# A change to a kernel

A Trainium2 kernel in Tile for eight cores. Each change is traced through the code before it is run; then its result is given, and at the end why.

## The inputs

From the reference program:

~~~python
kernel_name = 'mk_decoder_postln_d1_seqx_r4_0e3bf9'
~~~

The reference program's inputs, by name, type and shape, before any split over the cores:

~~~text
x: bfloat16 [8, 112, 512]
ctx_512: bfloat16 [8, 375, 128]
L0_attn_wq_down: bfloat16 [384, 512]
L0_attn_wq_up: bfloat16 [2048, 384]
L0_attn_wq_rope: bfloat16 [1024, 384]
L0_attn_q_norm_w: bfloat16 [384]
L0_attn_wkv_down: bfloat16 [128, 512]
L0_attn_kv_norm_w: bfloat16 [128]
L0_attn_wkv_up: bfloat16 [4096, 128]
L0_attn_wk_rope: bfloat16 [64, 512]
L0_attn_wo: bfloat16 [512, 2048]
L0_xattn_Wq: bfloat16 [512, 512]
L0_xattn_Wkv_expand: bfloat16 [1024, 128]
L0_xattn_Wout: bfloat16 [512, 512]
L0_ffn_gate_w: bfloat16 [512, 16]
L0_ffn_gate_b: bfloat16 [16]
L0_ffn_ew1: bfloat16 [16, 512, 128]
L0_ffn_eb1: bfloat16 [16, 128]
L0_ffn_ew2: bfloat16 [16, 128, 512]
L0_ffn_eb2: bfloat16 [16, 512]
L0_ffn_sw1: bfloat16 [2, 512, 2048]
L0_ffn_sb1: bfloat16 [2, 2048]
L0_ffn_sw2: bfloat16 [2, 2048, 512]
L0_ffn_sb2: bfloat16 [2, 512]
~~~

## The kernel

This version passes the check below. Parts that the changes do not touch are left out, as marked.

~~~python
import contextlib
import math
import ml_dtypes
import numpy as np
import concourse.bass as bass
import concourse.tile as tile
from concourse import mybir
from concourse.libnrt import PhysicalAddress, get_dma_mask_from_physical, logical_to_physical_core_id
BF = mybir.dt.bfloat16
F16 = mybir.dt.float16
F32 = mybir.dt.float32
ACT = mybir.ActivationFunctionType
ALU = mybir.AluOpType
AX = mybir.AxisListType
POOL = mybir.EngineType.Pool
T = 112
D = 512
# ... lines 18 to 20 left out
ARMS = 512
# ... lines 22 to 51 left out
        for two in range(2):
# ... lines 53 to 59 left out
def _peers(arm):
    base = arm.logical - arm.logical % 8
    out = []
    for r in range(8):
        pa = PhysicalAddress.from_phys(logical_to_physical_core_id(base + r, arm.node_id_4, trn_type="TRN2"))
        out.append((pa, get_dma_mask_from_physical(arm.pa.phys, pa.phys)))
    return out
def kernel(tc, ins, outs):
    nc = tc.nc
    out = outs[0]
    I = {k.replace("L0_", ""): v for k, v in ins.items()}
    V, S, P, G = nc.vector, nc.scalar, nc.tensor, nc.gpsimd
# ... lines 72 to 74 left out
    with contextlib.ExitStack() as st:
        pool = st.enter_context(tc.tile_pool(name="sb", bufs=1))
        wk = st.enter_context(tc.tile_pool(name="wk", bufs=2))
# ... lines 78 to 80 left out
        def sb(shape, name, dt=BF):
            return pool.tile(shape, dt, name=name)
        def mm_t():
            return pmm.tile([128, 512], F32, name="mmp", tag="mm")
        def tp_t(dt=BF):
            return ptp.tile([128, 512 if dt == F32 else 1024], dt, name="tpp", tag="tp")
        def tm_t():
            return pmm.tile([128, 1024], BF, name="mmb", tag="mm")
        def acc_t(tag):
            return pac.tile([128, 512], F32, name="acc" + tag, tag="acc" + tag)
        S.preload_act_table_set("natural_log_exp_and_others")
        every = [sb([T, 4, D], f"every{h}") for h in range(2)]
        st.enter_context(tc.manual_schedule(engines=MANUAL))
# ... lines 94 to 96 left out
        wqd = sb([128, 3, 512], "wqd")
        wkd = sb([128, 2, 512], "wkd")
        nwb = sb([T, 512], "nwb")
        ctx = sb([T, 128], "ctx")
        gw = sb([128, 4, 16], "gw")
        gb = sb([T, 16], "gb")
        bia = sb([24, 128], "bia")
        b2 = sb([18, 512], "b2")
        sw1 = [sb([128, 4, 1024], f"sw1_{q}") for q in range(2)]
        sw2 = [sb([128, 8, 512], f"sw2_{q}") for q in range(2)]
        ew1 = sb([128, 8, 512], "ew1")
        ew2 = sb([128, 8, 512], "ew2")
        wkvu = sb([128, 8, 128], "wkvu")
        wqr = sb([128, 2, 384], "wqr")
        wos = sb([128, 4, 512], "wos")
        xwq = sb([128, 4, 128], "xwq")
        xwo = sb([128, 4, 128], "xwo")
        xwkv = sb([128, 2, 128], "xwkv")
        mineC = sb([128, 1280], "mineC", F16)
        scr = sb([1, 2], "scr", F16)
        wqu = sw2[1][:].rearrange("p a b -> p (a b)")[:, 0:1536].rearrange("p (k c) -> p k c", k=4)
        def load_ffn():
            nc.sync.dma_start(scr[:], agC[0:1, 0, 0:2])
            for q in range(2):
                src = I["ffn_sw1"][0, :, q * 1024 : (q + 1) * 1024].rearrange("(p k) h -> p k h", k=4)
                nc.sync.dma_start(sw1[q][:], src)
            for q in range(2):
                src = I["ffn_sw2"][0, q * 1024 : (q + 1) * 1024, :].rearrange("(j p) d -> p j d", p=128)
                nc.sync.dma_start(sw2[q][:], src)
            nc.sync.dma_start(ew1[:], I["ffn_ew1"].rearrange("e (p k) h -> p e (k h)", k=4))
            nc.sync.dma_start(ew2[:], I["ffn_ew2"].rearrange("e p d -> p e d"))
        wrv = I["attn_wk_rope"].rearrange("(i two) c -> two i c", two=2)
# ... lines 129 to 160 stand in the diff
        sinT = rope[:, T : 2 * T]
        cosN = rope[0:T, 2 * T : 2 * T + 32]
        sinN = rope[0:T, 2 * T + 32 : 2 * T + 96]
        warm = wk.tile([128, 512], BF, name="warm", bufs=1)
        V.memset(warm[:], 0.0)
        tp = tp_t(F32)
# ... lines 167 to 173 stand in the diff
            return t
        eps6 = const("eps6", 1e-6)
        eps5 = const("eps5", 1e-5)
        euler = const("euler", math.e)
        lsc = const("lsc", -0.5 * math.log(192.0))
# ... lines 179 to 184 left out
        id16 = sb([128, 128], "id16", F16)
        V.tensor_copy(id16[:], ident)
        a1 = [sb([128, 2, 3, 192], f"a1_{i}", F16) for i in range(4)]
        a2 = [sb([128, 2048], f"a2_{i}", F16) for i in range(4)]
        bo = [sb([128, 2048], f"bo_{i}", F16) for i in range(4)]
        agC = sb([128, 4, 1280], "agC", F16)
        x3 = sb([T, D], "x3")
# ... lines 192 to 194 left out
        a1f = [t[:].rearrange("p c ch f -> p (c ch f)") for t in a1]
# ... lines 196 to 199 left out
        def out_w(s):
            return bo[s][:]
        with tc.collective(
            replica_groups=[list(range(8))],
            shared_outs=[t[:] for t in (*a1[1:], *a2[1:], *bo[1:], agC, x2m, cx, ypm, *every)],
            sems=18,
        ) as cc:
            def piece(arm, src, dst, flip, k):
                pa = _peers(arm)[arm.logical % 8 ^ flip][0]
                return ([src], [bass.Dst(dst, rid=pa.rid, pnc=pa.pnc, write_sem=cc.sems[k].sem)])
            def send(*pieces):
                cc.remote_dma_fused(
                    [bass.RemoteDMATransfer(dma_engine_mask=0xFFFF, pieces=list(pieces), alu_op=bass.HOSTGEN_ALU_COPY)]
                )
            def exchange():
                for arm in tc.SwitchCoreId([POOL], n=ARMS):
                    me = arm.logical % 8
                    def both(src, dsts, k):
                        send(piece(arm, src, dsts[2], 2, k), piece(arm, src, dsts[1], 1, k + 1))
                    def forward(buf, k, j):
                        cc.wait_inc(cc.sems[k], 16, acquire=[buf[2][:]], block_collective=True)
                        flat = [t[:].rearrange("p a b c -> p (a b c)") if len(t.shape) == 4 else t[:] for t in buf[2:]]
                        send(piece(arm, flat[0], flat[1], 1, j))
                    both(a1f[0], a1f, 0)
                    both(a2[0][:], [t[:] for t in a2], 3)
                    forward(a1, 0, 2)
                    forward(a2, 3, 5)
                    both(bo[0][:], [t[:] for t in bo], 6)
                    mine, over = agC[:, me % 4, :], agC[:, (me ^ 2) % 4, :]
                    send(piece(arm, mineC[:], mine, 2, 9), piece(arm, mineC[:], mine, 1, 10), piece(arm, mineC[:], mine, 0, 10))
                    forward(bo, 6, 8)
                    cc.wait_inc(cc.sems[9], 16, acquire=[agC[:]], block_collective=True)
                    send(piece(arm, over, over, 1, 11))
                for i, buf in enumerate((a1, a2, bo)):
                    cc.wait_inc(cc.sems[3 * i + 1], 16, acquire=[buf[1][:]])
                    cc.wait_inc(cc.sems[3 * i + 2], 16, acquire=[buf[3][:]])
                cc.wait_inc(cc.sems[10], 32, acquire=[agC[:]])
                cc.wait_inc(cc.sems[11], 16, acquire=[agC[:]])
            tp = tp_t()
            for k in range(4):
                P.transpose(tp[:, k * T : (k + 1) * T], xs[:, k * 128 : (k + 1) * 128], ident[0:T, 0:T])
            xT = sb([128, 4, T], "xT")
            V.tensor_copy(xT[:].rearrange("p k t -> p (k t)"), tp[:, 0 : 4 * T])
# ... lines 243 to 256 stand in the diff
                P.matmul(ps2[0:T, 0:64], xT[:, k, :], wdT[:, k, 512:576], start=(k == 0), stop=(k == 3))
            tpr = tm_t()
            for i in range(6):
                P.transpose(tpr[:, i * 128 : (i + 1) * 128], wqr[:, i // 3, (i % 3) * 128 : (i % 3 + 1) * 128], ident)
            tv = tpr[:, 0:768].rearrange("p (i f) -> p i f", i=6)
            av = a1[0][:].rearrange("p c ch f -> p (c ch) f")
            junk = sb([T, 512], "junk")
            ss = sb([T, 2], "ss", F32)
            S.activation(junk[:, 0:384], ps[0:T, 0:384], ACT.Square, scale=1.0 / math.sqrt(384.0), accum_out=ss[:, 0:1])
            S.activation(junk[:, 384:512], ps[0:T, 384:512], ACT.Square, scale=1.0 / math.sqrt(128.0), accum_out=ss[:, 1:2])
            V.tensor_copy(av[:, :, 0:128], tv)
            V.tensor_copy(av[:, :, 128:192], tv[:, :, 0:64])
            lg = sb([T, 2], "lg", F32)
            S.activation(lg[:], ss[:], ACT.Ln, bias=eps6[0:T, :])
# ... lines 271 to 282 stand in the diff
            V.scalar_tensor_tensor(kvn[:], ps[0:T, 384:512], rst[:, 1:2], nwb[:, 384:512], ALU.mult, ALU.mult)
# ... lines 284 to 297 stand in the diff
                V.tensor_sub(krr[:, 2 + h, :, h, :], k1[:], krr[:, h, :, h, :])
            maskb = mask.unsqueeze(1).broadcast_to([T, 4, T])
            qaT = sb([128, 16, T], "qaT", F16)
            qhi = sb([128, 8, T], "qhi", F16)
            qlo = sb([128, 8, T], "qlo", F16)
            vv = sb([T, 16, 128], "vv", F16)
            y = acc_t("0")
            tiles = {}
            def f2(ap):
                return ap.rearrange("p a b -> p (a b)")
            def vproj(g):
                ps = mm_t()
                P.matmul(ps[0:T, :], kvcT[:], abs_w(g)[:, 1536:2048], start=True, stop=True)
                (S.copy if g % 2 else V.tensor_copy)(f2(vv[:, 4 * g : 4 * g + 4, :]), ps[0:T, :])
            def q_rope_mm(g):
                ps = mm_t()
                for sw in range(2):
                    for c in range(2):
                        for ch in range(3):
                            P.matmul(
                                ps[:, (2 * sw + c) * T : (2 * sw + c + 1) * T],
                                rope_w(g)[:, c, ch, 64 * sw : 64 * sw + 128],
                                qcT[:, ch, :],
                                start=(ch == 0),
                                stop=(ch == 2),
                            )
                tiles["qr", g] = ps
            def q_rope(g):
                ps = tiles["qr", g]
                t1 = wk.tile([128, 2, T], F32, name="t1")
                t2 = wk.tile([128, 2, T], F32, name="t2")
                V.tensor_mul(t1[:], ps[:, 0 : 2 * T].rearrange("p (c t) -> p c t", c=2), cosT.unsqueeze(1).broadcast_to([128, 2, T]))
                V.tensor_mul(
                    t2[:], ps[:, 2 * T : 4 * T].rearrange("p (c t) -> p c t", c=2), sinT.unsqueeze(1).broadcast_to([128, 2, T])
                )
                V.tensor_add(f2(t1[:]), f2(t1[:]), f2(t2[:]))
                S.copy(f2(qhi[:, 2 * g : 2 * g + 2, :]), f2(t1[:]))
                tiles["t1", g] = t1
            def q_low(g):
                V.tensor_sub(f2(qlo[:, 2 * g : 2 * g + 2, :]), f2(tiles["t1", g][:]), f2(qhi[:, 2 * g : 2 * g + 2, :]))
            def q_abs(g):
                ps = mm_t()
                for j in range(4):
                    for ch in range(3):
                        P.matmul(
                            ps[:, j * T : (j + 1) * T],
                            abs_w(g)[:, ch * 512 + j * 128 : ch * 512 + (j + 1) * 128],
                            qcT[:, ch, :],
                            start=(ch == 0),
                            stop=(ch == 2),
                        )
                S.copy(f2(qaT[:, 4 * g : 4 * g + 4, :]), ps[:, 0 : 4 * T])
            def scores(g):
                ps = mm_t()
                P.matmul(ps[0:T, 0 : 4 * T], ident[0:T, 0:T], maskb, start=True, stop=False)
                for v in range(2):
                    for c in range(2):
                        o = ps[0:T, 2 * c * T : 2 * (c + 1) * T]
                        P.matmul(o, qhi[:, 2 * g + c, :], kpad[:, 2 * v : 2 * v + 2, :], start=False, stop=False)
                for j in range(4):
                    P.matmul(ps[0:T, j * T : (j + 1) * T], qaT[:, 4 * g + j, :], kvcT[:], start=False, stop=False)
                for c in range(2):
# ... lines 360 to 415 stand in the diff
                    for j in range(4):
                        P.transpose(
                            tp[:, hh * 512 + j * 128 : hh * 512 + (j + 1) * 128],
                            wos[:, j, (2 * hf + hh) * 128 : (2 * hf + hh + 1) * 128],
                            ident,
# ... lines 421 to 465 stand in the diff
                for c in range(4):
                    P.matmul(
                        ps[:, c * T : (c + 1) * T],
                        agC[:, c // 2, 1024 + (c % 2) * 128 : 1152 + (c % 2) * 128],
                        ctxT[:],
# ... lines 471 to 532 stand in the diff
            x1T = sb([128, 4, T], "x1T", F16)
            V.tensor_copy(f2(x1T[:]), tp[:, 0 : 4 * T])
            V.tensor_sub(hl1[:, 1, :], x32[:], hl1[:, 0, :])
            qpT = sb([128, 4, T], "qpT", F16)
            busy(idle, 1)
            ps = acc_t("1")
            for c in range(4):
                for k in range(4):
                    P.matmul(
                        ps[:, c * T : (c + 1) * T],
                        agC[:, c, k * 128 : (k + 1) * 128],
                        x1T[:, k, :],
# ... lines 545 to 551 stand in the diff
            for c in range(4):
# ... lines 553 to 566 stand in the diff
                    sh[:],
                    sx[j][0:T, 0 : 4 * T].rearrange("p (j k) -> p j k", j=4),
                    nmx[j][:].unsqueeze(2).broadcast_to([T, 4, T]),
                )
                return sh
            def x_exp(j, sh):
                p = wk.tile([T, 4, T], F16, name=f"px{j}", bufs=1)
                if sh is not None:
                    S.activation(f2(p[:]), f2(sh[:]), ACT.Exp)
# ... lines 576 to 582 stand in the diff
                    P.transpose(tp[0:T, c * T : (c + 1) * T], px[j][:, c, :], id16[0:T, 0:T])
                pT = wk.tile([T, 4, T], F16, name=f"pTx{j}", bufs=1)
                copy(f2(pT[:]), tp[0:T, 0 : 4 * T])
                pTx[j] = pT
            def x_pv(j):
                for c in range(4):
                    h = 4 * c + j
                    P.matmul(po[c // 2][:, h % 8, :], pTx[j][:, c, :], v33[:, h, :], start=True, stop=True)
# ... lines 591 to 624 stand in the diff
                    P.transpose(
                        tp[:, i * T : (i + 1) * T], xon[:, 4 * c : 4 * c + 4, :].rearrange("p h d -> p (h d)"), id16[0:T, 0:T]
                    )
                tps.append(tp)
# ... lines 629 to 637 stand in the diff
            def x2_transposes(e):
                tp = tp_t(F16)
# ... lines 640 to 646 stand in the diff
                send(piece(arm, f2(x2T[:, 0:4, :]), f2(x2m[:]), 1, 12))
            cc.wait_inc(cc.sems[12], 16, acquire=[x2m[:]])
            units = [(0, 0), (0, 4), (0, 8)] + [(1, c) for c in range(0, 24, 4)] + [(0, 12), (0, 16), (0, 20)]
            ys = {}
            hps = {}
            hTs = {}
            def w1(u):
                who, first = units[u]
# ... lines 655 to 662 left out
            def gelu(u):
                who, first = units[u]
                hT = wk.tile([128, 4, T], BF, name="hT", bufs=4)
                for j in range(4):
                    n = first + j
                    S.activation(hT[:, j, :], hps[u][:, j * T : (j + 1) * T], ACT.Gelu, bias=b1[:, n : n + 1])
                if first >= 16:
                    hg = wk.tile([128, 4, T], BF, name="hG", bufs=4)
# ... lines 671 to 688 stand in the diff
            w1(1)
            ps = tp_t(F32)
            for k in range(8):
                P.matmul(ps[0:T, 0:16], x2T[:, k, :], gw[:, k % 4, :], start=(k == 0), stop=(k == 7))
            gelu(0)
            gl = sb([T, 16], "gl", F32)
            V.tensor_add(gl[:], ps[0:T, 0:16], gb[:])
# ... lines 696 to 698 left out
            V.tensor_scalar(ga[:], gl[:], top[:, 0:1], None, ALU.subtract)
            ge = sb([T, 16], "ge", F32)
            G.tensor_tensor(ge[:], euler[0:T, :].broadcast_to([T, 16]), ga[:], ALU.pow)
# ... lines 702 to 709 stand in the diff
            V.tensor_reduce(gs[:], ge[:], AX.X, ALU.add)
            gr = sb([T, 1], "gr", F32)
            V.reciprocal(gr[:], gs[:])
            gm = sb([T, 16], "gm", F32)
            V.tensor_scalar(gm[:], gl[:], top[:, 1:2], gr[:], ALU.is_ge, ALU.mult)
# ... lines 715 to 731 left out
            def combine():
# ... lines 733 to 736 left out
                for arm in tc.SwitchCoreId([POOL], n=ARMS):
                    h = arm.logical % 2
                    send(
                        piece(arm, cT[8 * (1 - h) : 8 * (1 - h) + 8, :], cx[:, 1, :], 1, 13),
                        piece(arm, cT[8 * h : 8 * h + 8, :], cx[:, 0, :], 0, 13),
                    )
# ... lines 743 to 749 stand in the diff
                    bcast(2 * u - 13)
                w1(u)
                gelu(u - 1)
                w2(u - 2)
                if u == 10:
                    half = sb([T, D], "half", F16)
                    V.tensor_copy(half[:], ys[1][0:T, :])
                    for arm in tc.SwitchCoreId([POOL], n=ARMS):
                        send(piece(arm, half[:], ypm[:], 1, 14))
                    cc.wait_inc(cc.sems[14], 16, acquire=[ypm[:]])
            gelu(11)
# ... lines 761 to 769 stand in the diff
                cc.remote_dma_fused(
                    [
                        bass.RemoteDMATransfer(
                            dma_engine_mask=m,
                            srcs=[x3[:]],
                            dsts=[bass.Dst(every[me // 4][:, me % 4, :], rid=pa.rid, pnc=pa.pnc, write_sem=cc.sems[16 + me // 4].sem)],
# ... lines 776 to 779 left out
                if me == 0:
                    for half, inc in ((0, 64), (1, 32)):
                        cc.wait_inc(cc.sems[16 + half], inc, acquire=[every[half][:]])
                        nc.sync.dma_start(out[4 * half : 4 * half + 4].rearrange("r t d -> t r d"), every[half][:])
~~~

## The check

Each version is built for the chip and then run in the instruction-level simulator with its race detector on. The run must end, and the outputs must be finite and agree with the reference within bounds. A version can fail by a data race, a semaphore race, a deadlock, NaN or inf, wrong values, a read of memory that it has not written, or a refusal by the build. The simulator fills memory that was never written with NaN and refuses most reads of bytes that still belong to an earlier tile. Tile gives a tile its slot at its first write; tiles of one tag take their slots in the order in which the code first writes them, while other ready work may be reordered; a deadlock over slots is found when the kernel is built.

## Change 1, to the kernel above

~~~diff
--- before.py
+++ after.py
@@ -129,32 +129,32 @@
         wqv = I["attn_wq_rope"].rearrange("(h hi two) c -> two hi h c", h=2, two=2)
         nc.sync.dma_start(con[:, 0:128], cdram[:, 0:128])
         nc.scalar.dma_start(xs[:], I["x"][0, :, :])
-        nc.sync.dma_start(wkd[:, 0, :], I["attn_wkv_down"][:, :])
-        nc.scalar.dma_start(wkd[0:32, 1, :], wrv[0])
-        nc.sync.dma_start(wqd[:, 0, :], I["attn_wq_down"][0:128, :])
+        nc.sync.dma_start(wqd[:], I["attn_wq_down"].rearrange("(j p) d -> p j d", p=128))
+        nc.scalar.dma_start(wkd[:, 0, :], I["attn_wkv_down"][:, :])
+        nc.sync.dma_start(wkd[0:32, 1, :], wrv[0])
         nc.scalar.dma_start(wkd[32:64, 1, :], wrv[1])
-        for j in range(1, 3):
-            nc.sync.dma_start(wqd[:, j, :], I["attn_wq_down"][128 * j : 128 * j + 128, :])
         for e in range(2):
             nc.sync.dma_start(wqr[64 * e : 64 * e + 64], wqv[e])
+        nc.sync.dma_start(wkvu[:], I["attn_wkv_up"].rearrange("(h p) c -> p h c", p=128))
+        nc.sync.dma_start(nwb[:, 0:384], I["attn_q_norm_w"].rearrange("(o e) -> o e", o=1).broadcast_to([T, 384]))
+        nc.sync.dma_start(nwb[:, 384:512], I["attn_kv_norm_w"].rearrange("(o e) -> o e", o=1).broadcast_to([T, 128]))
         nc.sync.dma_start(rope[0:T, 2 * T :], rdram[0:T, 2 * T :])
         nc.sync.dma_start(wqu, I["attn_wq_up"].rearrange("(h p) c -> p h c", p=128))
-        nc.sync.dma_start(nwb[:, 0:384], I["attn_q_norm_w"].rearrange("(o e) -> o e", o=1).broadcast_to([T, 384]))
-        nc.sync.dma_start(nwb[:, 384:512], I["attn_kv_norm_w"].rearrange("(o e) -> o e", o=1).broadcast_to([T, 128]))
-        nc.sync.dma_start(wkvu[:], I["attn_wkv_up"].rearrange("(h p) c -> p h c", p=128))
         nc.sync.dma_start(rope[:, 0 : 2 * T], rdram[:, 0 : 2 * T])
         nc.sync.dma_start(con[0:T, 128:240], cdram[0:T, 128:240])
-        nc.sync.dma_start(wos[:], I["attn_wo"].rearrange("(j p) c -> p j c", p=128))
-        nc.sync.dma_start(xwq[:], I["xattn_Wq"].rearrange("p (k c) -> p k c", k=4))
-        nc.sync.dma_start(xwkv[:], I["xattn_Wkv_expand"].rearrange("(k p) c -> p k c", p=128))
-        nc.sync.dma_start(xwo[:], I["xattn_Wout"].rearrange("(k p) c -> p k c", p=128))
-        nc.sync.dma_start(ctx[:], I["ctx_512"][0, 0:T, :])
-        nc.sync.dma_start(bia[0:16, :], I["ffn_sb1"].rearrange("s (j p) -> (s j) p", p=128))
-        nc.sync.dma_start(bia[16:24, :], I["ffn_eb1"][:, :])
-        nc.sync.dma_start(gw[:], I["ffn_gate_w"].rearrange("(p k) e -> p k e", k=4))
-        nc.sync.dma_start(gb[:], I["ffn_gate_b"].rearrange("(o e) -> o e", o=1).broadcast_to([T, 16]))
-        nc.sync.dma_start(b2[0:16, :], I["ffn_eb2"][:, :])
-        nc.sync.dma_start(b2[16:18, :], I["ffn_sb2"][:, :])
+        def load_wo():
+            nc.sync.dma_start(wos[:], I["attn_wo"].rearrange("(j p) c -> p j c", p=128))
+        def load_small():
+            nc.sync.dma_start(xwq[:], I["xattn_Wq"].rearrange("p (k c) -> p k c", k=4))
+            nc.sync.dma_start(xwkv[:], I["xattn_Wkv_expand"].rearrange("(k p) c -> p k c", p=128))
+            nc.sync.dma_start(xwo[:], I["xattn_Wout"].rearrange("(k p) c -> p k c", p=128))
+            nc.sync.dma_start(ctx[:], I["ctx_512"][0, 0:T, :])
+            nc.sync.dma_start(bia[0:16, :], I["ffn_sb1"].rearrange("s (j p) -> (s j) p", p=128))
+            nc.sync.dma_start(bia[16:24, :], I["ffn_eb1"][:, :])
+            nc.sync.dma_start(gw[:], I["ffn_gate_w"].rearrange("(p k) e -> p k e", k=4))
+            nc.sync.dma_start(gb[:], I["ffn_gate_b"].rearrange("(o e) -> o e", o=1).broadcast_to([T, 16]))
+            nc.sync.dma_start(b2[0:16, :], I["ffn_eb2"][:, :])
+            nc.sync.dma_start(b2[16:18, :], I["ffn_sb2"][:, :])
         ident = con[:, 0:128]
         mask = con[0:T, 128:240]
         cosT = rope[:, 0:T]
@@ -167,7 +167,7 @@
         def busy(out, n):
             for _ in range(n):
                 P.matmul(out[:, 0:512], warm[:, 0:128], warm[:], start=True, stop=True)
-        busy(tp, 8)
+        busy(tp, 7)
         def const(name, val):
             t = sb([128, 1], name, F32)
             V.memset(t[:], val)
@@ -243,14 +243,14 @@
             wdT = sb([128, 4, 576], "wdT")
             ps = acc_t("0")
             ps2 = acc_t("1")
-            for j in (3, 4, 0, 1, 2):
+            for j in (0, 1, 2, 3, 4):
                 tp = tm_t() if j < 3 else tp_t()
                 n = 64 if j == 4 else 128
                 for k in range(4):
                     src = wqd[:, j, k * 128 : (k + 1) * 128] if j < 3 else wkd[0:n, j - 3, k * 128 : (k + 1) * 128]
                     P.transpose(tp[:, k * 128 : k * 128 + n], src, ident[0:n, 0:n])
                 tv = tp[:, 0:512].rearrange("p (k n) -> p k n", k=4)
-                (S.copy if j in (3, 0) else V.tensor_copy)(wdT[:, :, j * 128 : j * 128 + n], tv[:, :, 0:n])
+                (S.copy if j in (0, 3) else V.tensor_copy)(wdT[:, :, j * 128 : j * 128 + n], tv[:, :, 0:n])
             for k in range(4):
                 P.matmul(ps[0:T, :], xT[:, k, :], wdT[:, k, 0:512], start=(k == 0), stop=(k == 3))
             for k in range(4):
@@ -271,12 +271,6 @@
             rst = sb([T, 2], "rst", F32)
             S.activation(rst[:, 0:1], lg[:, 0:1], ACT.Exp, scale=-0.5, bias=lsc[0:T, :])
             S.activation(rst[:, 1:2], lg[:, 1:2], ACT.Exp, scale=-0.5)
-            k1 = sb([T, 2, 32], "k1", F32)
-            k2 = sb([T, 2, 32], "k2", F32)
-            V.tensor_mul(k1[:], ps2[0:T, 0:64].rearrange("p (two i) -> p two i", two=2), cosN.unsqueeze(1).broadcast_to([T, 2, 32]))
-            V.tensor_mul(k2[:, 0, :], ps2[0:T, 32:64], sinN[:, 0:32])
-            V.tensor_mul(k2[:, 1, :], ps2[0:T, 0:32], sinN[:, 32:64])
-            V.tensor_add(k1[:], k1[:], k2[:])
             qn = sb([T, 384], "qn", F16)
             kvn = sb([T, 128], "kvn", F16)
             V.scalar_tensor_tensor(qn[:], ps[0:T, 0:384], rst[:, 0:1], nwb[:, 0:384], ALU.mult, ALU.mult)
@@ -284,14 +278,32 @@
             qcT = sb([128, 3, T], "qcT", F16)
             kvcT = sb([128, T], "kvcT", F16)
             kpad = sb([128, 4, T], "kpad", F16)
-            busy(acc_t("1"), 4)
+            def absorb(ch, copy):
+                pa = mm_t() if ch < 3 else tm_t()
+                for hh in range(4):
+                    o = pa[:, hh * 128 : hh * 128 + 128]
+                    if ch < 3:
+                        P.matmul(o, wqu[:, hh, ch * 128 : (ch + 1) * 128], wkvu[:, 2 * hh, :], start=True, stop=True)
+                    else:
+                        P.transpose(o, wkvu[:, 2 * hh + 1, :], ident)
+                copy(a2[0][:, ch * 512 : (ch + 1) * 512], pa[:, 0:512])
+            busy(tp_t(F32), 2)
+            absorb(3, S.copy)
             tp = tp_t(F16)
             for j in range(3):
                 P.transpose(tp[:, j * T : (j + 1) * T], qn[:, j * 128 : (j + 1) * 128], id16[0:T, 0:T])
             P.transpose(tp[:, 3 * T : 4 * T], kvn[:], id16[0:T, 0:T])
-            busy(acc_t("1"), 2)
             V.tensor_copy(qcT[:].rearrange("p k t -> p (k t)"), tp[:, 0 : 3 * T])
             S.copy(kvcT[:], tp[:, 3 * T : 4 * T])
+            absorb(0, S.copy)
+            k1 = sb([T, 2, 32], "k1", F32)
+            k2 = sb([T, 2, 32], "k2", F32)
+            V.tensor_mul(k1[:], ps2[0:T, 0:64].rearrange("p (two i) -> p two i", two=2), cosN.unsqueeze(1).broadcast_to([T, 2, 32]))
+            V.tensor_mul(k2[:, 0, :], ps2[0:T, 32:64], sinN[:, 0:32])
+            V.tensor_mul(k2[:, 1, :], ps2[0:T, 0:32], sinN[:, 32:64])
+            V.tensor_add(k1[:], k1[:], k2[:])
+            absorb(1, V.tensor_copy)
+            absorb(2, S.copy)
             for h in range(2):
                 V.tensor_copy(krr[:, h, :, h, :], k1[:])
             for h in range(2):
@@ -360,56 +372,67 @@
                     o = ps[0:T, 2 * c * T : 2 * (c + 1) * T]
                     P.matmul(o, qlo[:, 2 * g + c, :], kpad[:, 0:2, :], start=False, stop=(c == 1))
                 tiles["s", g] = ps
-            def row_max(g):
-                nm = wk.tile([T, 4], F32, name="nm")
+            def part(kind, g, js, shape, dt):
+                if js[0] == 0:
+                    tiles[kind, g] = wk.tile(shape, dt, name=kind)
+                return tiles[kind, g]
+            ALL4 = (0, 1, 2, 3)
+            def row_max(g, js=ALL4):
+                nm = part("nm", g, js, [T, 4], F32)
+                a, n = js[0], len(js)
                 V.tensor_reduce(
-                    nm[:], tiles["s", g][0:T, 0 : 4 * T].rearrange("p (j k) -> p j k", j=4), AX.X, ALU.max, negate=True
+                    nm[:, a : a + n],
+                    tiles["s", g][0:T, a * T : (a + n) * T].rearrange("p (j k) -> p j k", j=n),
+                    AX.X,
+                    ALU.max,
+                    negate=True,
                 )
-                tiles["nm", g] = nm
-            def exps(g):
+            def exps(g, js=ALL4):
                 ps, nm = tiles["s", g], tiles["nm", g]
-                p = wk.tile([T, 4, T], F16, name="p")
-                z = wk.tile([T, 4], F32, name="z")
-                for j in range(4):
+                p = part("p", g, js, [T, 4, T], F16)
+                z = part("z", g, js, [T, 4], F32)
+                for j in js:
                     S.activation(
                         p[:, j, :], ps[0:T, j * T : (j + 1) * T], ACT.Exp, bias=nm[:, j : j + 1], accum_out=z[:, j : j + 1]
                     )
-                tiles["p", g] = (p, z)
-            def normalise(g):
-                p, z = tiles["p", g]
-                rz = wk.tile([T, 4], F32, name="rz")
-                V.reciprocal(rz[:], z[:])
-                pn = wk.tile([T, 4, T], F16, name="pn")
-                for j in range(4):
+            def normalise(g, js=ALL4):
+                p, z = tiles["p", g], tiles["z", g]
+                rz = part("rz", g, js, [T, 4], F32)
+                pn = part("pn", g, js, [T, 4, T], F16)
+                a, n = js[0], len(js)
+                V.reciprocal(rz[:, a : a + n], z[:, a : a + n])
+                for j in js:
                     V.tensor_scalar_mul(pn[:, j, :], p[:, j, :], rz[:, j : j + 1])
-                tiles["pn", g] = pn
-            def transp(g):
+            def transp(g, js=ALL4, copy=V.tensor_copy):
                 tp = tp_t(F16)
-                for j in range(4):
+                a, n = js[0], len(js)
+                for j in js:
                     P.transpose(tp[0:T, j * T : (j + 1) * T], tiles["pn", g][:, j, :], id16[0:T, 0:T])
-                pT = wk.tile([T, 4, T], F16, name="pT")
-                V.tensor_copy(f2(pT[:]), tp[0:T, 0 : 4 * T])
-                tiles["pT", g] = pT
-            def pv(g):
+                pT = part("pT", g, js, [T, 4, T], F16)
+                copy(f2(pT[:, a : a + n, :]), tp[0:T, a * T : (a + n) * T])
+            def pv(g, js=ALL4, copy=S.copy):
                 pT = tiles["pT", g]
-                po = acc_t("1")
-                for j in range(4):
+                if js[0] == 0:
+                    tiles["po", g] = acc_t("1")
+                po = tiles["po", g]
+                a, n = js[0], len(js)
+                for j in js:
                     P.matmul(po[:, j * T : (j + 1) * T], vv[:, 4 * g + j, :], pT[:, j, :], start=True, stop=True)
-                oT = wk.tile([128, 4, T], F16, name="oT")
-                S.copy(f2(oT[:]), po[:, 0 : 4 * T])
-                tiles["o", g] = oT
-            def oproj(g):
+                oT = part("oT", g, js, [128, 4, T], F16)
+                copy(f2(oT[:, a : a + n, :]), po[:, a * T : (a + n) * T])
+            def oproj(g, js=ALL4, halves=1):
                 if g == 0:
                     P.matmul(y[0:T, :], ident[0:T, 0:T], xs[:], start=True, stop=False)
-                for j in range(4):
-                    h = 4 * g + j
-                    P.matmul(
-                        y[0:T, :],
-                        tiles["o", g][:, j, :],
-                        out_w(g)[:, j * 512 : (j + 1) * 512],
-                        start=False,
-                        stop=(h == 15),
-                    )
+                w = 512 // halves
+                for h in range(halves):
+                    for j in js:
+                        P.matmul(
+                            y[0:T, h * w : (h + 1) * w],
+                            tiles["oT", g][:, j, :],
+                            out_w(g)[:, j * 512 + h * w : j * 512 + (h + 1) * w],
+                            start=False,
+                            stop=(g == 3 and j == 3),
+                        )
             def out_cols(hf):
                 tp = tm_t()
                 for hh in range(2):
@@ -421,45 +444,39 @@
                         )
                 (S.copy if hf else V.tensor_copy)(bo[0][:, hf * 1024 : (hf + 1) * 1024], tp[:])
             q_rope_mm(0)
+            q_rope(0)
+            nc.sync.dma_start(scr[:], qcT[0:1, 0, 0:2])
+            load_wo()
             tp = tp_t(F16)
             for v in range(4):
                 P.transpose(tp[:, v * T : (v + 1) * T], krr[:, v].rearrange("p a b c -> p (a b c)"), id16[0:T, 0:T])
             S.copy(kpad[:].rearrange("p k t -> p (k t)"), tp[:, 0 : 4 * T])
-            q_rope(0)
-            for ch in range(4):
-                pa = mm_t() if ch < 3 else tm_t()
-                for hh in range(4):
-                    o = pa[:, hh * 128 : hh * 128 + 128]
-                    if ch < 3:
-                        P.matmul(o, wqu[:, hh, ch * 128 : (ch + 1) * 128], wkvu[:, 2 * hh, :], start=True, stop=True)
-                    else:
-                        P.transpose(o, wkvu[:, 2 * hh + 1, :], ident)
-                (S.copy if ch % 2 else V.tensor_copy)(a2[0][:, ch * 512 : (ch + 1) * 512], pa[:, 0:512])
             q_abs(0)
-            out_cols(0)
+            nc.sync.dma_start(scr[:], qaT[0:1, 0, 0:2])
+            load_small()
             q_low(0)
             scores(0)
             row_max(0)
-            out_cols(1)
             exps(0)
             vproj(0)
-            tp = tm_t()
-            for k in range(4):
-                P.transpose(tp[:, k * 128 : (k + 1) * 128], xwq[:, k, :], ident)
-                P.transpose(tp[:, 512 + k * 128 : 640 + k * 128], xwo[:, k, :], ident)
-            V.tensor_copy(mineC[:, 0:1024], tp[:])
-            tp = tp_t()
-            for k in range(2):
-                P.transpose(tp[:, k * 128 : (k + 1) * 128], xwkv[:, k, :], ident)
-            P.transpose(tp[:, 256 : 256 + T], ctx[:], ident[0:T, 0:T])
-            P.transpose(tp[:, 384:408], bia[:], ident[0:24, 0:24])
-            S.copy(mineC[:, 1024:1280], tp[:, 0:256])
+            out_cols(0)
+            out_cols(1)
+            def late_prep():
+                tp = tm_t()
+                for k in range(4):
+                    P.transpose(tp[:, k * 128 : (k + 1) * 128], xwq[:, k, :], ident)
+                    P.transpose(tp[:, 512 + k * 128 : 640 + k * 128], xwo[:, k, :], ident)
+                V.tensor_copy(mineC[:, 0:1024], tp[:])
+                tp = tp_t()
+                for k in range(2):
+                    P.transpose(tp[:, k * 128 : (k + 1) * 128], xwkv[:, k, :], ident)
+                P.transpose(tp[:, 256 : 256 + T], ctx[:], ident[0:T, 0:T])
+                P.transpose(tp[:, 384:408], bia[:], ident[0:24, 0:24])
+                S.copy(mineC[:, 1024:1280], tp[:, 0:256])
+                S.copy(ctxT[:], tp[:, 256 : 256 + T])
+                V.tensor_copy(b1[:], tp[:, 384:408])
             ctxT = sb([128, T], "ctxT")
-            S.copy(ctxT[:], tp[:, 256 : 256 + T])
             b1 = sb([128, 24], "b1", F32)
-            V.tensor_copy(b1[:], tp[:, 384:408])
-            exchange()
-            load_ffn()
             xkT = sb([128, 4, T], "xkT", F16)
             def xkeys():
                 ps = mm_t()
@@ -471,62 +488,86 @@
                         start=True,
                         stop=True,
                     )
-                S.copy(f2(xkT[:]), ps[:, 0 : 4 * T])
+                S.activation(f2(xkT[:]), ps[:, 0 : 4 * T], ACT.Copy, scale=1.0 / math.sqrt(32.0))
             def xvals():
                 ps = mm_t()
                 P.matmul(ps[0:T, :], ctxT[:], agC[:, 2:4, 1024:1280], start=True, stop=True)
                 V.tensor_copy(v33[:, :, 0:32], ps[0:T, :].rearrange("p (h d) -> p h d", h=16))
-            for g in range(4):
-                if g > 0:
-                    scores(g)
-                    row_max(g)
-                    transp(g - 1)
-                    exps(g)
-                if g < 3:
-                    q_rope_mm(g + 1)
-                    q_rope(g + 1)
+            q_rope_mm(1)
+            q_rope(1)
+            late_prep()
+            exchange()
+            load_ffn()
+            q_low(1)
+            normalise(0)
+            q_abs(1)
+            vproj(1)
+            for g in range(1, 3):
+                scores(g)
+                row_max(g)
+                transp(g - 1)
+                exps(g)
+                q_rope_mm(g + 1)
+                q_rope(g + 1)
                 if g > 1:
                     oproj(g - 2)
-                if g > 0:
-                    pv(g - 1)
+                pv(g - 1)
                 normalise(g)
-                if g < 3:
-                    q_low(g + 1)
-                    q_abs(g + 1)
-                    vproj(g + 1)
+                q_low(g + 1)
+                q_abs(g + 1)
+                vproj(g + 1)
+            A, B = (0, 1), (2, 3)
+            scores(3)
+            row_max(3, A)
+            exps(3, A)
+            row_max(3, B)
+            transp(2)
+            exps(3, B)
+            oproj(1)
+            pv(2, copy=V.tensor_copy)
+            normalise(3, A)
+            transp(3, A)
+            oproj(2)
+            normalise(3, B)
+            pv(3, A)
+            transp(3, B)
             xkeys()
+            oproj(3, A)
+            pv(3, B)
             xvals()
-            oproj(2)
-            transp(3)
-            pv(3)
-            oproj(3)
+            oproj(3, B, 2)
             def layernorm(yps, nm):
-                st6 = sb([T, 6], "st" + nm, F32)
-                V.bn_stats(st6[:], yps)
+                st6 = sb([T, 2, 6], "st" + nm, F32)
+                for h in range(2):
+                    V.bn_stats(st6[:, h, :], yps[:, 256 * h : 256 * h + 256])
                 mv = sb([T, 2], "mv" + nm, F32)
                 V.bn_aggr(mv[:], st6[:])
-                rs = sb([T, 1], "rs" + nm, F32)
                 l = sb([T, 1], "l" + nm, F32)
                 S.activation(l[:], mv[:, 1:2], ACT.Ln, bias=eps5[0:T, :])
+                rs = sb([T, 1], "rs" + nm, F32)
                 S.activation(rs[:], l[:], ACT.Exp, scale=-0.5)
-                return mv[:, 0:1], rs
+                nmr = sb([T, 1], "nmr" + nm, F32)
+                V.scalar_tensor_tensor(nmr[:], mv[:, 0:1], -1.0, rs[:], ALU.mult, ALU.mult)
+                return mv[:, 0:1], rs, nmr
+            def norm(o, yps, stats):
+                mu, rs, nmr = stats
+                V.tensor_scalar(o[:, 0:256], yps[:, 0:256], mu, rs[:], ALU.subtract, ALU.mult)
+                S.activation(o[:, 256:512], yps[:, 256:512], ACT.Identity, bias=nmr[:], scale=rs[:])
             def norm_hi(yps, nm, table=None):
-                mu, rs = layernorm(yps, nm)
+                stats = layernorm(yps, nm)
+                hl = sb([T, 2, D], "hl" + nm, F16)
+                norm(hl[:, 0, :], yps, stats)
                 if table:
                     S.preload_act_table_set(table)
-                hl = sb([T, 2, D], "hl" + nm, F16)
-                V.tensor_scalar(hl[:, 0, :], yps, mu, rs[:], ALU.subtract, ALU.mult)
-                nmr = sb([T, 1], "nmr" + nm, F32)
-                V.scalar_tensor_tensor(nmr[:], mu, -1.0, rs[:], ALU.mult, ALU.mult)
                 x32 = sb([T, D], "x32" + nm, F32)
-                S.activation(x32[:], yps, ACT.Identity, bias=nmr[:], scale=rs[:])
+                S.activation(x32[:], yps, ACT.Identity, bias=stats[2][:], scale=stats[1][:])
                 return hl, x32
             hl1, x32 = norm_hi(y[0:T, :], "1")
             sx = [mm_t() for _ in range(4)]
             for j in range(4):
                 P.matmul(sx[j][0:T, 0 : 4 * T], ident[0:T, 0:T], maskb, start=True, stop=False)
             idle = acc_t("1")
-            busy(idle, 5)
+            busy(idle, 3)
             tp = tp_t(F16)
             for k in range(4):
                 P.transpose(tp[:, k * T : (k + 1) * T], hl1[:, 0, k * 128 : (k + 1) * 128], id16[0:T, 0:T])
@@ -545,7 +586,7 @@
                         start=(k == 0),
                         stop=(k == 3),
                     )
-            V.tensor_scalar_mul(f2(qpT[:]), ps[:, 0 : 4 * T], 1.0 / math.sqrt(32.0))
+            V.tensor_copy(f2(qpT[:]), ps[:, 0 : 4 * T])
             y = acc_t("0")
             for e in range(2):
                 P.matmul(y[0:T, :], id16[0:T, 0:T], hl1[:, e, :], start=(e == 0), stop=False)
@@ -553,14 +594,14 @@
                 for j in range(4):
                     rows = slice(32 * j, 32 * j + 32)
                     P.matmul(sx[j][0:T, c * T : (c + 1) * T], qpT[rows, c, :], xkT[rows, c, :], start=False, stop=(c == 3))
-            nmx, px = [], []
+            nmx, px = {}, {}
             pTx = {}
             def x_max(j):
                 nm = wk.tile([T, 4], F32, name=f"nmx{j}", bufs=1)
                 V.tensor_reduce(
                     nm[:], sx[j][0:T, 0 : 4 * T].rearrange("p (j k) -> p j k", j=4), AX.X, ALU.max, negate=True
                 )
-                nmx.append(nm)
+                nmx[j] = nm
             def x_shift(j):
                 sh = wk.tile([T, 4, T], F32, name="sh")
                 V.tensor_add(
@@ -576,7 +617,7 @@
                 else:
                     for c in range(4):
                         S.activation(p[:, c, :], sx[j][0:T, c * T : (c + 1) * T], ACT.Exp, bias=nmx[j][:, c : c + 1])
-                px.append(p)
+                px[j] = p
             def x_transp(j, copy):
                 tp = tp_t(F16)
                 for c in range(4):
@@ -591,34 +632,33 @@
             idle = acc_t("1")
             busy(idle, 4)
             x_max(0)
+            x_exp(0, None)
             x_max(1)
-            sh1 = x_shift(1)
-            x_exp(0, None)
-            x_exp(1, sh1)
-            x_max(2)
+            x_exp(1, None)
             x_max(3)
             sh3 = x_shift(3)
-            x_transp(0, S.copy)
-            busy(idle, 1)
+            x_exp(3, sh3)
+            x_max(2)
+            x_exp(2, None)
+            po = [t[0:T, 0:264].rearrange("p (h d) -> p h d", h=8) for t in (mm_t(), mm_t())]
+            x_transp(0, V.tensor_copy)
+            busy(idle, 2)
             x_transp(1, V.tensor_copy)
             busy(idle, 1)
-            x_exp(2, None)
-            x_exp(3, sh3)
-            po = [t[0:T, 0:264].rearrange("p (h d) -> p h d", h=8) for t in (acc_t("1"), mm_t())]
             x_pv(0)
+            x_transp(3, V.tensor_copy)
             x_pv(1)
+            busy(idle, 1)
             x_transp(2, V.tensor_copy)
-            x_transp(3, V.tensor_copy)
+            x_pv(3)
             x_pv(2)
-            x_pv(3)
             xon = sb([T, 16, 32], "xon", F16)
-            idle = mm_t()
             tps = []
             for u in range(2):
                 rz = wk.tile([T, 8], F32, name="rzx")
                 V.reciprocal(rz[:], po[u][:, :, 32])
                 V.tensor_mul(xon[:, 8 * u : 8 * u + 8, :], po[u][:, :, 0:32], rz[:].unsqueeze(2).broadcast_to([T, 8, 32]))
-                busy(idle, 2 - u)
+                busy(idle, 1)
                 tp = tp_t(F16)
                 for i in range(2):
                     c = 2 * u + i
@@ -629,9 +669,17 @@
             for u in range(2):
                 oT = wk.tile([128, 2, T], F16, name="oTx")
                 (V.tensor_copy if u else S.copy)(f2(oT[:]), tps[u][:, 0 : 2 * T])
-                for i in range(2):
-                    c = 2 * u + i
-                    P.matmul(y[0:T, :], oT[:, i, :], agC[:, c, 512:1024], start=False, stop=(c == 3))
+                for h in range(u + 1):
+                    cols = slice(256 * h, 256 * h + 256) if u else slice(0, 512)
+                    for i in range(2):
+                        c = 2 * u + i
+                        P.matmul(
+                            y[0:T, cols],
+                            oT[:, i, :],
+                            agC[:, c, 512 + cols.start : 512 + cols.stop],
+                            start=False,
+                            stop=(c == 3),
+                        )
             hl2, x32 = norm_hi(y[0:T, :], "2", "gelu_and_others")
             x2T = sb([128, 8, T], "x2T", F16)
             x2v = hl2[:].rearrange("t e (p k) -> t e k p", k=4)
@@ -640,7 +688,7 @@
                 for k in range(4):
                     P.transpose(tp[:, k * T : (k + 1) * T], x2v[:, e, k, :], id16[0:T, 0:T])
                 V.tensor_copy(f2(x2T[:, 4 * e : 4 * e + 4, :]), tp[:, 0 : 4 * T])
-            busy(idle, 7)
+            busy(idle, 4)
             x2_transposes(0)
             busy(idle, 1)
             for arm in tc.SwitchCoreId([POOL], n=ARMS):
@@ -671,18 +719,15 @@
                     V.tensor_mul(hg[:], hT[:], cb[:, first - 16 : first - 12, who, :])
                     hT = hg
                 hTs[u] = hT
-            def w2(u):
+            def w2(u, halves=1):
                 who, first = units[u]
-                for j in range(4):
-                    n = first + j
-                    w = sw2[n // 8][:, n % 8, :] if n < 16 else ew2[:, n - 16, :]
-                    P.matmul(
-                        ys[who][0:T, :],
-                        hTs[u][:, j, :],
-                        w,
-                        start=(who == 1 and n == 0),
-                        stop=(n == 23),
-                    )
+                step = 512 // halves
+                for h in range(halves):
+                    cols = slice(h * step, (h + 1) * step)
+                    for j in range(4):
+                        n = first + j
+                        w = sw2[n // 8][:, n % 8, cols] if n < 16 else ew2[:, n - 16, cols]
+                        P.matmul(ys[who][0:T, cols], hTs[u][:, j, :], w, start=(who == 1 and n == 0), stop=(n == 23))
             w1(0)
             V.tensor_sub(hl2[:, 1, :], x32[:], hl2[:, 0, :])
             x2_transposes(1)
@@ -702,8 +747,7 @@
             w1(2)
             gelu(1)
             y = ys[0] = acc_t("0")
-            for e in range(2):
-                P.matmul(y[0:T, :], id16[0:T, 0:T], hl2[:, e, :], start=(e == 0), stop=False)
+            P.matmul(y[0:T, :], id16[0:T, 0:T], hl2[:, 0, :], start=True, stop=False)
             ys[1] = acc_t("1")
             w2(0)
             gs = sb([T, 1], "gs", F32)
@@ -743,7 +787,7 @@
                 cc.wait_inc(cc.sems[13], 32, acquire=[cx[:]])
                 P.matmul(y[0:T, :], cT[:], b2[:], start=False, stop=False)
             for u in range(4, 12):
-                if u == 5:
+                if u == 6:
                     combine()
                 if u in (7, 8):
                     bcast(2 * u - 14)
@@ -761,9 +805,8 @@
             S.preload_act_table_set("natural_log_exp_and_others")
             w2(10)
             P.matmul(y[0:T, :], id16[0:T, 0:T], ypm[:], start=False, stop=False)
-            w2(11)
-            mu, rs = layernorm(y[0:T, :], "3")
-            V.tensor_scalar(x3[:], y[0:T, :], mu, rs[:], ALU.subtract, ALU.mult)
+            w2(11, 2)
+            norm(x3, y[0:T, :], layernorm(y[0:T, :], "3"))
             for arm in tc.SwitchCoreId([POOL, mybir.EngineType.SP], n=ARMS):
                 pa, m = _peers(arm)[0]
                 me = arm.logical % 8
~~~

### Trace

1. The diff, in order.
- Loads: `wqd` becomes one DMA, `wkd`, `wkvu` and `nwb` are reordered, and the late loads move into `load_wo` and `load_small`.
- `busy(tp, 8)` becomes 7. The `wdT` loop runs 0 to 4.
- `k1`/`k2` move down. `absorb(ch, copy)` fills `a2[0]` earlier through tag `mm`.
- Softmax helpers take `js` and allocate through `part` (pool `wk`). `tiles["oT", g]` replaces `tiles["o", g]`.
- `scr` gates are added before the two load functions.
- `late_prep` wraps the `mineC`/`ctxT`/`b1` work. `q_rope_mm(1)`, `q_rope(1)` and `late_prep()` now stand before `exchange()`.
- The group loop is unrolled; group 3 is split into A and B.
- Layernorm uses two `bn_stats` halves, and `norm` splits its columns over two engines.
- Cross attention: the scale moves to `xkT`, `x_shift(1)` is dropped, `po` takes two `mm_t()`, and `idle` stays on `acc1`.
- FFN: `w2` gains halves, the low residual matmul is dropped, and `combine` moves to u == 6.

2. Loads. `wqd` is [128, 3, 512], and `"(j p) d -> p j d"` with p=128 turns a 384 x 512 source into that shape. `wkd[0:32, 1, :]` and `wkd[32:64, 1, :]` are both still written, which covers `n = 64` at j = 4. Each tensor of `load_small` and `load_wo` is loaded before its first use: `wos` before `out_cols(0)`, and `xwq`, `ctx` and `bia` before `late_prep()`. This closes.

3. The gates. `nc.sync.dma_start(scr[:], qcT[0:1, 0, 0:2])` copies two F16 values into an F16 [1, 2] tile, so there is no cast. `qcT` was written by `V.tensor_copy` earlier. `qaT[0:1, 0, 0:2]` follows `q_abs(0)`, whose `S.copy` writes rows 0 to 3 of dim 1. This closes.

4. `absorb`. Does it read `wqu` after `load_ffn` overwrites `sw2[1]`, which it aliases? All four calls come before `load_ffn()`. The result columns `ch * 512` for ch = 3, 0, 1, 2 cover 0 to 2047 of `a2[0]` before `q_abs(0)`. `ps2` is read later by `k1`, but the next `acc_t("1")` write is `pv(0)`, since the warm-up matmuls now use `tp_t(F32)`. This closes.

5. The moved group-1 query. The new order is:
`q_rope_mm(1)`, `q_rope(1)`, `late_prep()`, `exchange()`.
In the old order `exchange()` and `load_ffn()` came before the loop whose g = 0 trip called `q_rope_mm(1)`. So a read has moved across the exchange. Which bytes does it read, and who writes them?
- The read is `rope_w(g)[:, c, ch, 64 * sw : 64 * sw + 128]` with c in 0..1, ch in 0..2 and a last index up to 191. The body of `rope_w` is left out.
- The printed tiles of shape [128, 2, 3, 192] are the four `a1`. The sibling `out_w(s)` returns `bo[s][:]`. Group g uses its own four heads, so `rope_w(1)` is taken as `a1[1]`.
- The local code fills only `a1[0]`, through `av = a1[0][:]`. No printed local instruction writes `a1[1]`.
- `a1[1]` is in `shared_outs`. Its bytes come from the peer with flip 1: `both(a1f[0], a1f, 0)` sends `piece(arm, src, dsts[1], 1, k + 1)`, which raises `cc.sems[1]`.
- The receiver takes them by `cc.wait_inc(cc.sems[3 * i + 1], 16, acquire=[buf[1][:]])` with i = 0, at the end of `exchange()`.

So 12 matmuls of `q_rope_mm(1)` read `a1[1]` before the acquire that pairs with the peer's write.

6. Could another edge order that read after the arrival? PE predecessors of `q_rope_mm(1)` are `out_cols(1)`, `out_cols(0)`, `vproj(0)`, `scores(0)` and so on. They depend on local loads and local copies only, and no earlier printed wait names sems 0 to 11. A dependency on the acquire cannot be formed, because the acquire follows in program order; at most the acquire waits for the read. The peer is a different core, and its remote write depends on its own `a1[0]`, not on this core's matmuls. Nothing closes the suspicion. The Trainium skill (DMA: Bandwidth & Descriptors) says the ordering an author has for a DMA's data is the completion semaphore, once the full increment has arrived; that wait is absent here.

7. What does the read meet? `a1[0]` is complete after the `av` copies, well before `absorb`, `scores(0)` and `out_cols(0)`, which itself waits for the gated `wos` load. If the POOL sends wait piece by piece, the peer's write probably lands before or during the read: the value may be right, yet the two accesses are unordered. If the switch block holds all sends until `mineC` is ready, the bytes are unwritten NaN when read, with the remote write following unordered. Both cases contain an unordered remote write and PE read of the same SBUF bytes.

8. Are `q_abs(1)` and `vproj(1)` affected? They read `abs_w(1)`, but stand after `exchange()` and therefore after the acquire for i = 1. Only `rope_w(1)` is early.

9. Slots of tag `mm`. The four `sx` tiles show at least four slots, assuming no other tag shares them. The two new `po` tiles are first written in `x_pv(0)`, after all four `x_exp` calls in program order, so the `sx` slots have finished readers. `tps` keeps two `tp` tiles, as before. `part` allocates when `js[0] == 0`, and A = (0, 1) always comes first. This closes without a slot cycle.

10. Accumulation. `pv(3, B)` uses `start=True` in the bank where A's results sit. The PSUM page states that such a start clears bits, not data, and no group stays open there. `oproj(3, B, 2)`, the halves in cross attention and `w2(11, 2)` all use `start=False` into banks whose columns were already started. The `pv(3, B)` case closes.

11. Layernorm. Two `bn_stats` of 256 columns fill [T, 2, 6] before `bn_aggr`. `nmr = -mean * rs` matches `Identity(rs * y + nmr)`. The ScalarE page lists identity among cheap functions found in every set. The `xkT` factor 1/sqrt(32) replaces the same factor on `qpT`. Dropping `hl2[:, 1, :]` from the residual costs about half an F16 ulp. This closes.

12. `combine` at u = 6 still precedes `bcast(0)` at u = 7, and `gelu(7)`, the first reader with `first >= 16` and who = 1, runs at u = 8. This closes.

13. The fault that ranks first is the read of `a1[1]` in `q_rope_mm(1)`, ahead of the `cc.sems[1]` acquire. It is unordered on every schedule. The likely form is a data race between the peer's remote write and the PE read; a read of unwritten bytes is the alternative if the sends start late. The forecast is a data race report.

Verdict before the run: it fails with a data race (chance of passing: 8 in 100).

### Result

The version read memory that it had not written, or went out of bounds.

~~~text
concourse.bass_interp.WorkerFailure: Worker process crashed during simulation: 1 (exit code 1), 2 (exit code 1), 3 (exit code 1), 4 (exit code 1), 5 (exit code 1), 6 (exit code 1), 7 (exit code 1), 8 (exit code 1)
Worker 1 raised RuntimeError: Attempt to read data for sbuf tensor a1_1_181 (id: 43) accessed memory that's uninitialized
(The other workers' errors are in this exception's `raised`, and on stderr.)
~~~

## Why change 1 failed

Another version passed the same check. Against the failing version (the hunks that bear on the fault; 3 others are left out):

~~~diff
--- before.py
+++ after.py
@@ -211,28 +211,32 @@
                 cc.remote_dma_fused(
                     [bass.RemoteDMATransfer(dma_engine_mask=0xFFFF, pieces=list(pieces), alu_op=bass.HOSTGEN_ALU_COPY)]
                 )
-            def exchange():
+            def fan_out(arm, src, dsts, k):
+                send(piece(arm, src, dsts[2], 2, k), piece(arm, src, dsts[1], 1, k + 1))
+            def forward(arm, src, dst, wait, k, landed):
+                cc.wait_inc(cc.sems[wait], 16, acquire=[landed], block_collective=True)
+                send(piece(arm, src, dst, 1, k))
+            def exchange_queries():
+                a2f = [t[:] for t in a2]
+                for arm in tc.SwitchCoreId([POOL], n=ARMS):
+                    fan_out(arm, a1f[0], a1f, 0)
+                    fan_out(arm, a2f[0], a2f, 3)
+                    forward(arm, a1f[2], a1f[3], 0, 2, a1[2][:])
+                    forward(arm, a2f[2], a2f[3], 3, 5, a2f[2])
+                for i, buf in enumerate((a1, a2)):
+                    cc.wait_inc(cc.sems[3 * i + 1], 16, acquire=[buf[1][:]])
+                    cc.wait_inc(cc.sems[3 * i + 2], 16, acquire=[buf[3][:]])
+            def exchange_outputs():
+                bof = [t[:] for t in bo]
                 for arm in tc.SwitchCoreId([POOL], n=ARMS):
                     me = arm.logical % 8
-                    def both(src, dsts, k):
-                        send(piece(arm, src, dsts[2], 2, k), piece(arm, src, dsts[1], 1, k + 1))
-                    def forward(buf, k, j):
-                        cc.wait_inc(cc.sems[k], 16, acquire=[buf[2][:]], block_collective=True)
-                        flat = [t[:].rearrange("p a b c -> p (a b c)") if len(t.shape) == 4 else t[:] for t in buf[2:]]
-                        send(piece(arm, flat[0], flat[1], 1, j))
-                    both(a1f[0], a1f, 0)
-                    both(a2[0][:], [t[:] for t in a2], 3)
-                    forward(a1, 0, 2)
-                    forward(a2, 3, 5)
-                    both(bo[0][:], [t[:] for t in bo], 6)
+                    fan_out(arm, bof[0], bof, 6)
                     mine, over = agC[:, me % 4, :], agC[:, (me ^ 2) % 4, :]
                     send(piece(arm, mineC[:], mine, 2, 9), piece(arm, mineC[:], mine, 1, 10), piece(arm, mineC[:], mine, 0, 10))
-                    forward(bo, 6, 8)
-                    cc.wait_inc(cc.sems[9], 16, acquire=[agC[:]], block_collective=True)
-                    send(piece(arm, over, over, 1, 11))
-                for i, buf in enumerate((a1, a2, bo)):
-                    cc.wait_inc(cc.sems[3 * i + 1], 16, acquire=[buf[1][:]])
-                    cc.wait_inc(cc.sems[3 * i + 2], 16, acquire=[buf[3][:]])
+                    forward(arm, bof[2], bof[3], 6, 8, bof[2])
+                    forward(arm, over, over, 9, 11, agC[:])
+                cc.wait_inc(cc.sems[7], 16, acquire=[bo[1][:]])
+                cc.wait_inc(cc.sems[8], 16, acquire=[bo[3][:]])
                 cc.wait_inc(cc.sems[10], 32, acquire=[agC[:]])
                 cc.wait_inc(cc.sems[11], 16, acquire=[agC[:]])
             tp = tp_t()
@@ -461,6 +465,7 @@
             vproj(0)
             out_cols(0)
             out_cols(1)
+            exchange_queries()
             def late_prep():
                 tp = tm_t()
                 for k in range(4):
@@ -496,7 +501,7 @@
             q_rope_mm(1)
             q_rope(1)
             late_prep()
-            exchange()
+            exchange_outputs()
             load_ffn()
             q_low(1)
             normalise(0)
~~~

The message names `a1_1`, the tile `a1[1]`, and says uninitialized bytes were read. The failing version calls `q_rope_mm(1)` before `exchange()`. That function's matmuls read `rope_w(g)[:, c, ch, 64 * sw : 64 * sw + 128]`. The body of `rope_w` is left out; the tile named makes it `a1[1]` for g = 1. No printed local line fills `a1[1]`: the only writer is the neighbour's `piece(arm, src, dsts[1], 1, k + 1)`, and its count is taken by `cc.wait_inc(cc.sems[3 * i + 1], 16, acquire=[buf[1][:]])` inside `exchange()`.

By default `cc.wait_inc` executes nothing: it makes this core's later reads and writes of the buffers in `acquire=` wait for the count. These matmuls come earlier in the code, so they do not wait for it, and they ran before the neighbour's bytes landed.

The repair splits `exchange()` and puts `exchange_queries()` after `out_cols(1)`, so the `a1` and `a2` sends and acquires precede `q_rope_mm(1)`. `exchange_outputs()` stays behind `late_prep()`, which fills `mineC`. That cures the ordering.

A chip could be harmed too: where the read comes before the arrival, PE uses stale SBUF contents as the rotary query weights of group 1. The DMA skill page gives the full completion semaphore as the sign that data has landed, and these matmuls do not wait for it.

The trace in hindsight. Steps 5 and 6 found the cause: the read of `a1[1]` moved ahead of its acquire. Step 7 and step 13 chose the wrong symptom. Step 7 said "the peer's write probably lands before or during the read", with no support for that timing, and step 13 made the unwritten read an alternative only "if the sends start late".

The printed code shows a first read that no wait for the arrival holds, of a buffer whose only writer is remote. The Pool sends of `exchange()` also come after `late_prep()` in the code. Nothing else writes `a1[1]`, so a read that runs before the arrival meets uninitialized bytes. The unordered write is real, but the run stopped at the read. How the send block is held back is not shown by the message.

Step 5 took `rope_w(1)` as `a1[1]`; the message confirms it. Step 11's rounding claim for the dropped `hl2[:, 1, :]` term was not tested by the failing run.

To carry over. When a matmul is moved ahead of a collective exchange, check whether its operand is filled only by a peer and whether the `acquire=` for that buffer still stands earlier in the code; with no local write, the read may meet unwritten bytes as well as race with the arrival.
